# A change to a kernel

A Trainium2 kernel in raw Bass. Each change is traced through the code before it is run; then its result is given, and at the end why.

## The inputs

From the reference program:

~~~python
kernel_name = 'mk_vit_tower_d1_tok_img256_r4_a5154c'
~~~

The reference program's inputs, by name, type and shape:

~~~text
x: float32 [16, 1, 224, 224]
L0_tok_pe_w: float32 [64, 1, 4, 4]
L0_tok_pe_b: float32 [64]
L0_tok_pe_ng: float32 [64]
L0_tok_pe_nb: float32 [64]
L0_tok_n1g: float32 [2, 64]
L0_tok_n1b: float32 [2, 64]
L0_tok_qkv_w: float32 [2, 192, 64]
L0_tok_qkv_b: float32 [2, 192]
L0_tok_rpb: float32 [2, 169, 8]
L0_tok_proj_w: float32 [2, 64, 64]
L0_tok_proj_b: float32 [2, 64]
L0_tok_n2g: float32 [2, 64]
L0_tok_n2b: float32 [2, 64]
L0_tok_w1: float32 [2, 256, 64]
L0_tok_b1: float32 [2, 256]
L0_tok_w2: float32 [2, 64, 256]
L0_tok_b2: float32 [2, 64]
L0_attn_W_fused: float32 [195, 64]
L0_attn_W0: float32 [64, 256]
L0_attn_W1: float32 [256, 64]
L0_attn_P0: float32 [64, 256]
L0_attn_P1: float32 [256, 64]
L0_ffn_gate_w: float32 [64, 8]
L0_ffn_gate_b: float32 [8]
L0_ffn_w1: float32 [8, 64, 256]
L0_ffn_b1: float32 [8, 256]
L0_ffn_w2: float32 [8, 256, 64]
L0_ffn_b2: float32 [8, 64]
~~~

## The kernel

This version passes the check below. Parts that the changes do not touch are left out, as marked.

~~~python
from contextlib import ExitStack
import concourse.bass as bass
from concourse import mybir
F32 = mybir.dt.float32
I32 = mybir.dt.int32
ALU = mybir.AluOpType
ACT = mybir.ActivationFunctionType
AX = mybir.AxisListType
B = 16
C = 64
WS = 7
NW = 8
# ... lines 13 to 20 left out
P = 128
# ... lines 22 to 24 left out
HV = HD + 1
F = 4 * C
# ... lines 27 to 29 left out
CH = 16
CHUNKS = T // CH
QKV3 = 3 * C + 3
FS = P // B
FI = F // FS
# ... lines 35 to 37 left out
TILES = 4
SIZE = TILES * P
SETS = TOKENS // SIZE
# ... lines 41 to 46 left out
class Steps:
    def __init__(self, sem, per):
        self.sem, self.per, self.base, self.n = sem, per, 0, 0
    def start(self, group, done=0):
        self.base, self.n = group * self.per, done
    def did(self, instruction):
        instruction.then_inc(self.sem, 1)
        self.n += 1
    def wait(self, engine):
        engine.wait_ge(self.sem, self.base + self.n)
    def end(self):
        assert self.n == self.per, (self.n, self.per)
class Group:
    def __init__(self, half, odd):
        self.half, self.odd, self.g = half, odd, half * 2 + odd
    def on(self, by):
        return Group(self.half + (self.odd + by) // 2, (self.odd + by) % 2)
# ... lines 64 to 67 left out
def after(engine, sem, value):
    if not isinstance(value, int) or value > 0:
        engine.wait_ge(sem, value)
def settle(engine):
    engine.nop(nofuse=True)
def ones_row(ap):
    return ap[C:C + 1]
def tokens(ap, half):
    return ap.rearrange("(p w) t c -> w t p c", w=2)[half]
def swin_block(nc, k, V, src, dst):
    with ExitStack() as ctx:
        def sb(name, shape, dt=F32):
            return ctx.enter_context(nc.sbuf_tensor(f"{name}_{k}", shape, dt))
        def sem(name):
            return ctx.enter_context(nc.semaphore(f"{name}_{k}"))
# ... lines 83 to 122 left out
        for name in ("pe", "ln1", "ln2"):
            norms[name] = dict(
# ... lines 125 to 128 left out
                chain=Steps(sem(f"{name}_chain"), 9 if name == "pe" else 7), rstd_ready=sem(f"{name}_rstd"))
# ... lines 130 to 148 left out
        def fill_bias():
            first = k_rows[HALF:HALF + N, 0, 0, :, :]
            for u in range(2):
                for w in range(NW):
                    for low, rows in enumerate((k_rows, low_k_rows)[:k + 1]):
                        kind = 2 * low + (w == NW - 1)
                        out = rows[HALF:HALF + N, u, w, :, :]
                        if k and kind:
                            m = masks[HALF:HALF + N, kind - 1, :].unsqueeze(1).broadcast_to([N, NH, N])
                            nc.vector.tensor_tensor(out, first, m, ALU.add)
                        elif (u, w) != (0, 0):
                            nc.vector.tensor_copy(out, first)
        with nc.Block() as block:
            n_loads = 12 if k else 15
            @block.sync
            def _(sp):
# ... lines 165 to 172 left out
                load(b_down[:, :], V["b2"][k:k + 1, :].broadcast_to([P, C]))
# ... lines 174 to 180 left out
                if k == 0:
                    load(w_pe[0:PIX, :], V["pe_t"][:, :])
                    load(w_pe[PIX:PIX + 1, :], V["pe_b"].rearrange("(a c) -> a c", a=1))
                    load(pe_gain[:, :], V["pe_ng"].rearrange("(a c) -> a c", a=1).broadcast_to([P, C]))
                    sp.dma_start(pe_shift[:, :], V["pe_nb"].rearrange("(a c) -> a c", a=1).broadcast_to([P, C])).then_inc(loaded, 16)
                sp.wait_ge(prep_act, 1)
                for w in range(1):
                    for rq in range(WS):
                        for h in range(NH):
                            base = V["rpb_t"][k, h, :]
                            row0 = HALF + rq * WS
                            src_ap = bass.AP(tensor=base.tensor, offset=base.offset + 13 * rq,
# ... lines 193 to 218 left out
            def _(dve):
# ... lines 220 to 245 left out
                nc.vector.tensor_tensor(folded[:, 0:3 * C], ps_a[0:1, 0:3 * C], bias_in[:, 0:3 * C], ALU.add).then_inc(prep, 1)
                nc.vector.tensor_tensor(folded[:, 3 * C:], ps_c[0:1, 0:F], bias_in[:, 3 * C:], ALU.add).then_inc(prep, 1)
# ... lines 248 to 259 left out
        def norm_stats(eng, name, group, x):
# ... lines 261 to 263 left out
            c.did(nc.vector.tensor_reduce(T["s"][:, :], x, AX.X, ALU.add))
# ... lines 265 to 267 left out
            c.did(nc.vector.tensor_tensor(T["xc"][:, :, :], x, T["m"][:, :].unsqueeze(2).broadcast_to([P, PAIRS, C]), ALU.subtract))
# ... lines 269 to 271 left out
            c.did(nc.vector.tensor_reduce(T["ss"][:, :], T["sq"][:, :, :], AX.X, ALU.add))
            c.wait(eng)
            c.did(nc.vector.tensor_scalar(T["var"][:, :], T["ss"][:, :], 1.0 / C, EPS, ALU.mult, ALU.add))
        def norm_apply(eng, name, group, affine=False):
# ... lines 276 to 280 left out
            c.did(nc.vector.tensor_tensor(out, T["xc"][:, :, :], T["rstd"][:, :].unsqueeze(2).broadcast_to([P, PAIRS, C]), ALU.mult))
            if affine:
                c.wait(eng)
                c.did(nc.vector.tensor_tensor(out, out, pe_gain[:, :].unsqueeze(1).broadcast_to([P, PAIRS, C]), ALU.mult))
# ... lines 285 to 287 left out
                c.did(nc.vector.tensor_tensor(xa[:, group.odd, :, :], out, pe_shift[:, :].unsqueeze(1).broadcast_to([P, PAIRS, C]), ALU.add))
            c.end()
        def rsqrt(eng, name, g):
            T = norms[name]
            eng.wait_ge(T["chain"].sem, g * T["chain"].per + 6)
            nc.gpsimd.tensor_tensor(T["rstd"][:, :], T["var"][:, :], neghalf[:, :], ALU.pow).then_inc(T["rstd_ready"], 1)
        PE_N, LN_N = norms["pe"]["chain"].per, 7
        def x_present(eng, group):
            if k == 0:
                eng.wait_ge(norms["pe"]["chain"].sem, group.g * PE_N + PE_N)
            else:
                eng.wait_ge(x_in[group.odd], group.half * 32 + 32)
        def rows_of(group):
            return low_k_rows if k and group.low else k_rows
        def sync_load(sp, group):
            g, u = group.g, group.odd
            if k == 0:
                after(sp, xp_psum, g - 1)
                sp.dma_start(patches[0:PIX, u, :, 0:N],
                             src[:, bass.ds(g, 1), :, :].rearrange("x g w t -> x (g w) t")).then_inc(x_in[u], 16)
            else:
                after(sp, norms["ln1"]["chain"].sem, (g - 2) * LN_N + LN_N)
                settle(sp)
                after(sp, xr_ready, g - 1)
                for half in range(2):
                    sp.dma_start(xa[HALF * half:HALF * half + N, u, :, :],
                                 tokens(src[bass.ds(g, 1)].rearrange("g w t c -> (g w) t c"), half)).then_inc(x_in[u], 16)
        def sync_store(sp, group):
            g, u = group.g, group.odd
            sp.wait_ge(out_ready, g + 1)
            for half in range(2):
                sp.dma_start(tokens(dst[bass.ds(g, 1)].rearrange("g w t c -> (g w) t c"), half),
                             xo[HALF * half:HALF * half + N, u, :, :]).then_inc(stored[u], 16)
        def pe_patch(pe, group):
            g, u = group.g, group.odd
            pe.wait_ge(x_in[u], group.half * 16 + 16)
            after(pe, v_ready, g - 1)
            if isinstance(g, int) and g == 1:
# ... lines 326 to 330 left out
        def pe_transpose(pe, out, x):
            settle(pe)
# ... lines 333 to 335 left out
        def pe_xt(pe, group):
# ... lines 337 to 339 left out
            if k == 0 and not (isinstance(g, int) and g + 1 >= GROUPS):
# ... lines 341 to 351 left out
        def pe_scores(pe, group, p):
# ... lines 353 to 358 left out
            for half in range(2):
                w = 2 * p + half
                i = nc.tensor.matmul(ps_s[p % 2][HALF * half:HALF * half + HALF, 0:KEYS],
# ... lines 362 to 373 left out
        def pe_pv(pe, group, p):
# ... lines 375 to 379 left out
            for half in range(2):
                for hp in range(NH // 2):
                    at = (p * 4 + hp) * 2 * HV
                    i = nc.tensor.matmul(ps_o[HALF * half:HALF * half + HALF, at:at + 2 * HV],
                                         probs_t[:, p % 2, hp, HALF * half:HALF * half + HALF],
                                         v_blk[:, u, 2 * p + half, hp, :], start=True, stop=True)
# ... lines 386 to 401 left out
        def pe_up(pe, group):
            pe.wait_ge(xt2_ready, group.g + 1)
            after(pe, out_ready, group.g)
            for f, bank in enumerate((ps_c, ps_d)):
# ... lines 406 to 444 left out
        def act_gelu(act, group):
            g = group.g
            after(act, y_psum, g)
            for f, bank in enumerate((ps_c, ps_d)):
# ... lines 449 to 459 left out
        def dve_shift(dve, group, p):
# ... lines 461 to 463 left out
            nc.vector.tensor_reduce(row_max[:, p % 2, :], s, AX.X, ALU.max).then_inc(max_ready, 1)
            after(dve, p_psum, g * 4 + (p - 1))
            dve.wait_ge(max_ready, g * 4 + (p + 1))
            nc.vector.tensor_tensor(probs[:, p % 2, :, 0:N], s, row_max[:, p % 2, :].unsqueeze(2).broadcast_to([P, NH, N]),
                                    ALU.subtract).then_inc(shifted, 1)
        def dve_v(dve, group):
# ... lines 470 to 474 left out
            for half in range(2):
                rows = v[HALF * half:HALF * half + HALF]
                nc.vector.tensor_copy(blk[0:HALF, half, :, :, 0:HD], rows[:, :, 0:NH:2, :])
                i = nc.vector.tensor_copy(blk[HALF:P, half, :, :, HV:HV + HD], rows[:, :, 1:NH:2, :])
            i.then_inc(v_ready, 1)
        def dve_oa(dve, group):
# ... lines 481 to 483 left out
            nc.vector.reciprocal(rec[:, :].unsqueeze(2), o[:, :, HD:HV]).then_inc(rec_ready, 1)
            dve.wait_ge(rec_ready, g + 1)
            after(dve, ot_psum, g)
            nc.vector.tensor_tensor(oa[:, :, :].rearrange("p a (h d) -> p (a h) d", d=HD), o[:, :, 0:HD],
                                    rec[:, :].unsqueeze(2).broadcast_to([P, PAIRS * NH, HD]), ALU.mult).then_inc(oa_ready, 1)
        def dve_x1(dve, group):
# ... lines 490 to 493 left out
            nc.vector.tensor_tensor(x1[:, u, :, :], xr[:, u, :, :], ps_d[:, 0:PAIRS * C].rearrange("p (a c) -> p a c", a=PAIRS),
                                    ALU.add).then_inc(x1_ready, 1)
# ... lines 496 to 500 left out
        def dve_out(dve, group):
            g, u = group.g, group.odd
            dve.wait_ge(y_psum, g + 1)
            after(dve, stored[u], group.half * 32)
            dve.wait_ge(x1b_ready, g + 1)
            nc.vector.tensor_tensor(xo[:, u, :, :], x1b[:, u, :, :], ps_c[:, 0:PAIRS * C].rearrange("p (a c) -> p a c", a=PAIRS),
                                    ALU.add).then_inc(out_ready, 1)
        def pool_residual(pool, group):
            x_present(pool, group)
            after(pool, x1_ready, group.g - 1)
            settle(pool)
            nc.gpsimd.tensor_copy(xr[:, group.odd, :, :], xa[:, group.odd, :, :]).then_inc(xr_ready, 1)
        def pool_x1b(pool, group):
# ... lines 514 to 516 left out
            settle(pool)
            nc.gpsimd.tensor_tensor(x1b[:, u, :, :], x1[:, u, :, :],
                                    b_down[:, :].unsqueeze(1).broadcast_to([P, PAIRS, C]), ALU.add).then_inc(x1b_ready, 1)
        def pool_keys(pool, group, part):
            g, u = group.g, group.odd
            if part == 0:
                pool.wait_ge(qk_ready, g * 2 + 2)
                after(pool, s_psum, g * 4 - 4)
                settle(pool)
            windows = slice(part * NW // 2, (part + 1) * NW // 2)
# ... lines 527 to 531 left out
        def steps(eng, step):
            def one(group, low):
                def do(piece, by, *rest):
                    other = group.on(by)
                    if isinstance(other.g, int):
# ... lines 537 to 543 left out
            def run(first, last, low=False):
                with eng.Fori(first // 2, last // 2) as i:
                    one(Group(i, 0), low)
                    one(Group(i, 1), low)
            def peel(first, last):
                for g in range(first, last):
# ... lines 550 to 642 left out
                    do(rstd("ln2"), -1)
                    do(pool_residual, 1)
                    if k == 0:
                        do(rstd("pe"), 3)
                    do(pool_x1b, -1)
                steps(pool, step)
def fast_weights(nc, V, x, scratch):
    with ExitStack() as ctx:
        def sb(name, shape, dt=F32):
            return ctx.enter_context(nc.sbuf_tensor("f_" + name, shape, dt))
        def sem(name):
            return ctx.enter_context(nc.semaphore("f_" + name))
        ps_t, ps_p0, ps_p1, ps_pred, ps_out, ps_flag = [
            ctx.enter_context(nc.psum_tensor(f"f_bank{i}", [P, 512], F32)) for i in range(6)]
        ps_p = [ps_p0, ps_p1]
        w_f = sb("w_f", [C, QKV3])
        ident = sb("ident", [P, P])
        same_image = sb("same_image", [P, P])
        ones = sb("ones", [P, P])
        neghalf = sb("neghalf", [P, 4])
        st = [sb(n, [P, FI, C]) for n in ("s0", "m0", "s1", "m1")]
        s0, m0, s1, m1 = st
        wp = sb("wp", [P, 2, FI, C])
        xs = sb("xs", [P, 2, C])
        xc = sb("xc", [P, 2, C])
        sq = sb("sq", [P, 2, 2 * C])
        small = sb("small", [P, 8, 4])
        xn = sb("xn", [P, 2, C])
        xnt = sb("xnt", [C, 2 * P])
        sg = sb("sg", [P, 2, QKV3])
        pr = sb("pr", [P, 2, QKV3])
        rows = sb("rows", [P, CH, QKV3])
        res = sb("res", [P, CH, C])
# ... lines 676 to 681 stand in the diff
        h, sig, act_, om, ds, da, dhs, h2, sig2, a2 = [sb(n, [P, FI]) for n in
                                                    ("h", "sig", "act", "om", "ds", "da", "dhs", "h2", "sig2", "a2")]
        pred, dp, dps, o_row = [sb(n, [P, C]) for n in ("pred", "dp", "dps", "o_row")]
        nz = sb("nz", [P, 8])
        flag = sb("flag", [P, 1], I32)
        loaded, prep, flag_ready = sem("loaded"), sem("prep"), sem("flag_ready")
        x_in, rows_in, kept, saved = sem("x_in"), sem("rows_in"), sem("kept"), sem("saved")
# ... lines 689 to 697 stand in the diff
        flag_psum, now_ready = sem("flag_psum"), sem("now_ready")
        flag_step = Steps(sem("flag_step"), 6)
        with nc.Block() as block:
            @block.sync
            def _(sp):
                sp.dma_start(w_f[:, :], V["w_fused_t"]).then_inc(loaded, 16)
                for j, (a, b) in enumerate((("W0_t", "P0_t"), ("W1", "P1"))):
                    for t, n in ((st[2 * j], a), (wp[:, j], b)):
                        src = V[n].rearrange("(s f) c -> s (f c)", s=FS).unsqueeze(0).broadcast_to([B, FS, FI * C])
                        sp.dma_start(t[:, :, :].rearrange("p f c -> p (f c)") , src).then_inc(loaded, 16)
            @block.gpsimd
            def _(pool):
                nc.gpsimd.memset(ident[:, :], 0.0).then_inc(prep, 1)
                nc.gpsimd.memset(same_image[:, :], 1.0).then_inc(prep, 1)
                nc.gpsimd.memset(neghalf[:, :], -0.5).then_inc(prep, 1)
                nc.gpsimd.memset(ones[:, :], 1.0).then_inc(prep, 1)
                pool.wait_ge(prep, 4)
                nc.gpsimd.affine_select(out=ident[:, :], in_=ident[:, :], compare_op=ALU.not_equal, fill=1.0,
                                        base=0, pattern=[[-1, P]], channel_multiplier=1).then_inc(prep, 1)
                blocks = same_image[:, :].rearrange("p (b s) -> p b s", s=FS)
                nc.gpsimd.affine_select(out=blocks, in_=blocks, compare_op=ALU.is_ge, fill=0.0, base=0,
                                        pattern=[[-FS, B], [0, FS]], channel_multiplier=1).then_inc(prep, 1)
                pool.wait_ge(prep, 6)
                nc.gpsimd.affine_select(out=blocks, in_=blocks, compare_op=ALU.is_ge, fill=0.0, base=FS - 1,
                                        pattern=[[FS, B], [0, FS]], channel_multiplier=-1).then_inc(prep, 1)
# ... lines 723 to 729 stand in the diff
                nc.vector.tensor_tensor(s1[:, :, :], s1[:, :, :], wp[:, 1], ALU.add)
        def chunks(eng, chunk, skipped=None):
            with eng.Fori(0, CHUNKS) as i:
                eng.wait_ge(flag_ready, i + 1)
                settle(eng)
                live = eng.value_load(flag[0:1, 0:1], min_val=0, max_val=P)
                with eng.If(live > 0):
                    chunk(eng, i)
                with eng.Else():
                    if skipped:
                        skipped(eng)
                    else:
                        eng.nop()
        def in_chunk(eng, i, step):
            def pair(t):
                for u in range(2):
                    step(i * CH + (t + u), t + u, u)
            pair(0)
            settle(eng)
            with eng.Fori(1, CH // 2 - 1) as half:
# ... lines 750 to 761 stand in the diff
                def chunk(sp, i):
                    at = i * CH
                    for j in range(2):
                        sp.dma_start(xs[:, j, :], x[:, bass.ds(at + 8 * j, 8), :]).then_inc(x_in, 16)
                    sp.wait_ge(row_ready, i + 1)
                    for j in range(2):
                        sp.dma_start(scratch[:, 8 * j:8 * j + 8, :], pr[:, j, :]).then_inc(kept, 16)
                    sp.wait_ge(kept, i * 32 + 32)
                    sp.dma_start(rows[:, :, :].rearrange("p t c -> p (t c)"),
# ... lines 771 to 777 stand in the diff
                    settle(sp)
                chunks(sp, chunk)
            @block.tensor
            def _(pe):
                def chunk(pe, i):
                    pe.wait_ge(pre.sem, i * pre.per + 7)
                    settle(pe)
                    for j in range(2):
                        nc.tensor.transpose(ps_t[0:C, j * P:(j + 1) * P], xn[:, j, :], ident[:, :]).then_inc(xt_psum, 1)
                    pe.wait_ge(xt_ready, i + 1)
                    settle(pe)
                    for j in range(2):
# ... lines 790 to 803 stand in the diff
                    nc.tensor.matmul(ps_flag[:, 0:1], ones[:, :], nz[:, 4:5], start=True, stop=True).then_inc(flag_psum, 1)
                chunks(pe, chunk)
            @block.scalar
            def _(act):
                def chunk(act, i):
                    act.wait_ge(xt_psum, i * 2 + 2)
                    nc.scalar.copy(xnt[:, :], ps_t[0:C, 0:2 * P]).then_inc(xt_ready, 1)
                    act.wait_ge(p_psum, i * 2 + 2)
                    for j in range(2):
                        nc.scalar.activation(sg[:, j, 0:3 * C], ps_p[j][:, 0:3 * C], ACT.Sigmoid).then_inc(sg_ready, 1)
                        nc.scalar.activation(pr[:, j, 3 * C:3 * C + 1], ps_p[j][:, 3 * C:3 * C + 1], ACT.Sigmoid, scale=-1.0).then_inc(sg_ready, 1)
                        nc.scalar.activation(pr[:, j, 3 * C + 1:QKV3], ps_p[j][:, 3 * C + 1:QKV3], ACT.Sigmoid).then_inc(sg_ready, 1)
                    act.wait_ge(rows_in, i * 32 + 32)
                    def row(t, u):
                        nc.scalar.copy(now[:, u, :], rows[:, bass.ds(t, 1), :].rearrange("p t c -> p (t c)")).then_inc(now_ready, 1)
                    def step(n, t, u):
# ... lines 820 to 825 stand in the diff
                        if u is not None and not (isinstance(t, int) and t + 1 >= CH):
                            row(t + 1, 1 - u)
                    row(0, 0)
                    in_chunk(act, i, step)
                chunks(act, chunk)
            @block.vector
            def _(dve):
                tt, ts, red = nc.vector.tensor_tensor, nc.vector.tensor_scalar, nc.vector.tensor_reduce
                def norms(c, i):
                    def pair(ap):
                        return ap.unsqueeze(2).broadcast_to([P, 2, C])
                    c.start(i)
                    dve.wait_ge(x_in, i * 32 + 32)
                    c.did(red(small[:, 0, 0:2], xs[:, :, :], AX.X, ALU.add))
                    c.wait(dve)
                    c.did(ts(small[:, 1, 0:2], small[:, 0, 0:2], 1.0 / C, None, ALU.mult))
                    c.wait(dve)
                    c.did(tt(xc[:, :, :], xs[:, :, :], pair(small[:, 1, 0:2]), ALU.subtract))
                    c.wait(dve)
                    c.did(tt(sq[:, :, 0:C], xc[:, :, :], xc[:, :, :], ALU.mult))
                    c.wait(dve)
                    c.did(red(small[:, 2, 0:2], sq[:, :, 0:C], AX.X, ALU.add))
                    c.wait(dve)
                    c.did(ts(small[:, 3, 0:2], small[:, 2, 0:2], 1.0 / C, EPS, ALU.mult, ALU.add))
                    dve.wait_ge(rs_ready, i * 2 + 1)
                    c.did(tt(xn[:, :, :], xc[:, :, :], pair(small[:, 4, 0:2]), ALU.mult))
                    dve.wait_ge(sg_ready, i * 6 + 6)
                    for j in range(2):
                        c.did(tt(pr[:, j, 0:3 * C], ps_p[j][:, 0:3 * C], sg[:, j, 0:3 * C], ALU.mult))
                    c.wait(dve)
                    c.did(tt(sq[:, :, :], pr[:, :, 0:2 * C], pr[:, :, 0:2 * C], ALU.mult))
                    c.wait(dve)
                    c.did(red(small[:, 5, 0:4], sq[:, :, :].rearrange("p j (a c) -> p (j a) c", a=2), AX.X, ALU.add))
                    c.did(ts(pr[:, :, 2 * C:3 * C], pr[:, :, 2 * C:3 * C], 2.0 / C, None, ALU.mult))
                    c.did(ts(pr[:, :, 3 * C + 1:3 * C + 2], pr[:, :, 3 * C + 1:3 * C + 2], -2.0 * LR, None, ALU.mult))
                    dve.wait_ge(rs_ready, i * 2 + 2)
                    c.did(ts(small[:, 7, 0:4], small[:, 6, 0:4], L2_LIMIT, None, ALU.min))
                    c.wait(dve)
                    for j in range(2):
                        v = pr[:, j, 0:2 * C].rearrange("p (a c) -> p a c", a=2)
                        c.did(tt(v, v, small[:, 7, 2 * j:2 * j + 2].unsqueeze(2).broadcast_to([P, 2, C]), ALU.mult))
                    c.end()
                    c.wait(dve)
                    nc.vector.tensor_copy(nz[:, 6:7], pr[:, 0, 0:1]).then_inc(row_ready, 1)
                stt = nc.vector.scalar_tensor_tensor
                def step(n, t, u):
                    c, a = learn, answer
                    if u is not None:
                        kk, v = (now[:, u, j * C:(j + 1) * C] for j in (1, 2))
                        keep, theta, eta = (now[:, u, 3 * C + j:3 * C + j + 1] for j in range(3))
                        c.start(n)
                        dve.wait_ge(now_ready, n + 1)
# ... lines 878 to 886 stand in the diff
                                     act_[:, part].unsqueeze(2).broadcast_to([P, 8, C]), ALU.mult))
                    if has_last(t):
# ... lines 889 to 897 stand in the diff
                        c.did(ts(dps[:, :], dp[:, :], theta, None, ALU.mult))
                        c.did(tt(prod_a[:, :, :], s1[:, :, :], wide(dp[:, :], 1), ALU.mult))
                    if has_last(t):
                        dve.wait_ge(gate2_ready, n)
                        a.did(tt(a2[:, :], h2[:, :], sig2[:, :], ALU.mult))
                    if u is not None:
                        c.wait(dve)
                        c.did(red(da[:, :], prod_a[:, :, :], AX.X, ALU.add))
                        c.wait(dve)
# ... lines 907 to 931 stand in the diff
                    settle(dve)
                    in_chunk(dve, i, step)
# ... lines 934 to 939 stand in the diff
                    c.did(red(nz[:, 4:5], nz[:, 0:4], AX.X, ALU.max))
                    dve.wait_ge(flag_psum, i + 1)
                    dve.wait_ge(saved, i * 16 + 16)
                    c.did(nc.vector.tensor_copy(nz[:, 5:6], ps_flag[:, 0:1]))
                    c.end()
                    c.wait(dve)
                    nc.vector.tensor_copy(flag[:, :], nz[:, 5:6]).then_inc(flag_ready, 1)
                chunks(dve, chunk, lambda dve: dve.sem_inc(flag_ready, 1))
            @block.gpsimd
            def _(pool):
                def chunk(pool, i):
                    pool.wait_ge(pre.sem, i * pre.per + 6)
                    nc.gpsimd.tensor_tensor(small[:, 4, 0:2], small[:, 3, 0:2], neghalf[:, 0:2], ALU.pow).then_inc(rs_ready, 1)
                    pool.wait_ge(pre.sem, i * pre.per + 11)
                    nc.gpsimd.tensor_tensor(small[:, 6, 0:4], small[:, 5, 0:4], neghalf[:, 0:4], ALU.pow).then_inc(rs_ready, 1)
                    def step(n, t, u):
                        at = n * learn.per
                        if u is not None:
                            pool.wait_ge(learn.sem, at + ACT_AT)
                            settle(pool)
                            nc.gpsimd.tensor_scalar(om[:, :], sig[:, :], -1.0, 1.0, ALU.mult, ALU.add).then_inc(pool_ds, 1)
                            pool.wait_ge(pool_ds, n * 2 + 1)
                            nc.gpsimd.tensor_tensor(ds[:, :], om[:, :], act_[:, :], ALU.mult).then_inc(pool_ds, 1)
                            pool.wait_ge(pool_ds, n * 2 + 2)
# ... lines 964 to 973 stand in the diff
                    in_chunk(pool, i, step)
                chunks(pool, chunk)
def experts(nc, V, x, out):
    with ExitStack() as ctx:
        def sb(name, shape, dt=F32):
            return ctx.enter_context(nc.sbuf_tensor("e_" + name, shape, dt))
        def sem(name):
            return ctx.enter_context(nc.semaphore("e_" + name))
        banks = [ctx.enter_context(nc.psum_tensor(f"e_bank{i}", [P, 512], F32)) for i in range(8)]
        ps_t, ps_small, ps_choice, ps_h0, ps_h1, ps_h2, ps_y0, ps_y1 = banks
        ps_h, ps_y = [ps_h0, ps_h1, ps_h2], [ps_y0, ps_y1]
        ps_logit, ps_cum, ps_tot = (ps_small[:, j * TILES * E:(j + 1) * TILES * E].rearrange("p (t e) -> p t e", e=E)
                                    for j in range(3))
        w1 = sb("w1", [P, E, F])
        w2 = sb("w2", [P, E, 2, C])
        b2 = sb("b2", [P, C])
        w_gate = sb("w_gate", [C, E])
        b_gate = sb("b_gate", [1, E])
        ones1 = sb("ones1", [1, P])
        ident = sb("ident", [P, P])
        upto = sb("upto", [P, P])
        ones = sb("ones", [P, P])
        rank = sb("rank", [P, TILES, E])
        neghalf = sb("neghalf", [P, TILES])
        xg = sb("xg", [P, 2, TILES, C])
        xr = sb("xr", [P, 2, TILES, C])
        xc, sq, xn = sb("xc", [P, TILES, C]), sb("sq", [P, TILES, C]), sb("xn", [P, TILES, C])
        s, m, ss, var, rstd = [sb(n, [P, TILES]) for n in ("s", "m", "ss", "var", "rstd")]
        xt = sb("xt", [P, 2, SIZE])
        top, low, first, total, share, pos, kept = [sb(n, [P, TILES]) for n in
                                                    ("top", "low", "first", "total", "share", "pos", "kept")]
        z, ez, eq, choice, place = [sb(n, [P, TILES, E]) for n in ("z", "ez", "eq", "choice", "place")]
        before = sb("before", [P, TILES + 1, E])
# ... lines 1007 to 1010 left out
        res = sb("res", [P, 2, TILES, C])
        loaded, prep, zeroed = sem("loaded"), sem("prep"), sem("zeroed")
        x_in, stored = [sem("x_in0"), sem("x_in1")], [sem("stored0"), sem("stored1")]
        ln = Steps(sem("ln"), 7)
        pick = Steps(sem("pick"), 17)
        end = Steps(sem("end"), 7)
# ... lines 1017 to 1023 left out
        with nc.Block() as block:
            @block.sync
            def _(sp):
# ... lines 1027 to 1033 left out
                load(w1[K1 - 1:K1, :, :], V["moe_b1"].unsqueeze(0))
# ... lines 1035 to 1063 left out
        def tiles(ap, g):
            return ap[bass.ds(g, 1)].rearrange("g t p c -> p (g t) c")
        x_t = x.rearrange("b t c -> (b t) c").rearrange("(g t p) c -> g t p c", t=TILES, p=P)
        out_t = out.rearrange("b t c -> (b t) c").rearrange("(g t p) c -> g t p c", t=TILES, p=P)
        def on_tiles(ap, n):
            return ap.unsqueeze(2).broadcast_to([P, TILES, n])
        def sync_load(sp, group):
            u = group.odd
            after(sp, ln.sem, (group.g - 2) * ln.per + ln.per)
            settle(sp)
            after(sp, xr_ready, group.g - 1)
            settle(sp)
            sp.dma_start(xg[:, u, :, :], tiles(x_t, group.g)).then_inc(x_in[u], 16)
        def sync_store(sp, group):
            u = group.odd
            sp.wait_ge(end.sem, group.g * end.per + end.per)
            settle(sp)
            sp.dma_start(tiles(out_t, group.g), res[:, u, :, :]).then_inc(stored[u], 16)
        def pe_xt(pe, group):
            pe.wait_ge(ln.sem, group.g * ln.per + ln.per)
            settle(pe)
# ... lines 1085 to 1087 left out
        def pe_logits(pe, group):
            pe.wait_ge(xt_ready, group.g + 1)
            after(pe, pick.sem, (group.g - 1) * pick.per + pick.per)
            settle(pe)
# ... lines 1092 to 1095 left out
        def pe_choice(pe, group):
            g = group.g
            pe.wait_ge(pick.sem, g * pick.per + 6)
            after(pe, choice_ready, g)
            settle(pe)
# ... lines 1101 to 1106 left out
        def pe_hidden(pe, group, n):
            g, u = group.g, group.odd
            e, half = n // 2, n % 2
# ... lines 1110 to 1113 left out
            nc.tensor.matmul(ps_h[n % 3][:, :], w1[:, e, half * P:(half + 1) * P], xt[:, u, :], start=True, stop=True).then_inc(h_psum, 1)
        def relu_of(eng, group, n):
            g = group.g
            if n < 0:
                if isinstance(g, int) and g == 0:
# ... lines 1119 to 1121 left out
        def pe_out(pe, group, n):
            g, u = group.g, group.odd
            e, half = n // 2, n % 2
            if n == 0:
                after(pe, end.sem, (g - 2) * end.per + end.per)
# ... lines 1127 to 1130 left out
            for t in range(TILES):
                i = nc.tensor.matmul(ps_y[u][:, t * C:(t + 1) * C], hid[:, n % 3, t * P:(t + 1) * P], w2[:, e, half, :],
# ... lines 1133 to 1146 left out
        def act_exp(act, group):
            act.wait_ge(pick.sem, group.g * pick.per + 2)
# ... lines 1149 to 1152 left out
        tt, ts, red = nc.vector.tensor_tensor, nc.vector.tensor_scalar, nc.vector.tensor_reduce
        def dve_norm(dve, group):
            u, g, c = group.odd, group.g, ln
            c.start(g)
            dve.wait_ge(x_in[u], group.half * 16 + 16)
            c.did(red(s[:, :], xg[:, u, :, :], AX.X, ALU.add))
# ... lines 1159 to 1161 left out
            c.did(tt(xc[:, :, :], xg[:, u, :, :], on_tiles(m[:, :], C), ALU.subtract))
            c.wait(dve)
            c.did(tt(sq[:, :, :], xc[:, :, :], xc[:, :, :], ALU.mult))
            c.wait(dve)
            c.did(red(ss[:, :], sq[:, :, :], AX.X, ALU.add))
            c.wait(dve)
            c.did(ts(var[:, :], ss[:, :], 1.0 / C, EPS, ALU.mult, ALU.add))
            dve.wait_ge(rstd_ready, g + 1)
            after(dve, xt_psum, g)
            c.did(tt(xn[:, :, :], xc[:, :, :], on_tiles(rstd[:, :], C), ALU.mult))
            c.end()
        def dve_choose(dve, group):
# ... lines 1174 to 1176 left out
            c.did(red(top[:, :], ps_logit, AX.X, ALU.max))
            c.wait(dve)
            c.did(tt(z[:, :, :], ps_logit, on_tiles(top[:, :], E), ALU.subtract))
# ... lines 1180 to 1182 left out
            c.did(tt(eq[:, :, :], eq[:, :, :], rank[:, :, :], ALU.mult))
            c.wait(dve)
            c.did(red(first[:, :], eq[:, :, :], AX.X, ALU.max))
            c.wait(dve)
            after(dve, count_psum, g)
            c.did(tt(choice[:, :, :], eq[:, :, :], on_tiles(first[:, :], E), ALU.is_equal))
            dve.wait_ge(ez_ready, g + 1)
            c.did(red(total[:, :], ez[:, :, :], AX.X, ALU.add))
            c.wait(dve)
            c.did(nc.vector.reciprocal(share[:, :], total[:, :]))
        def dve_count(dve, group):
# ... lines 1194 to 1197 left out
            for t in range(TILES):
                c.did(tt(before[:, t + 1, :], before[:, t, :], ps_tot[:, t, :], ALU.add))
                c.wait(dve)
            c.did(tt(place[:, :, :], before[:, 0:TILES, :], ps_cum, ALU.add))
            c.wait(dve)
            c.did(tt(place[:, :, :], place[:, :, :], choice[:, :, :], ALU.mult))
            c.wait(dve)
            c.did(red(pos[:, :], place[:, :, :], AX.X, ALU.add))
# ... lines 1206 to 1209 left out
            c.end()
        def dve_end(dve, group):
            g, u, c = group.g, group.odd, end
            c.start(g)
            dve.wait_ge(hid_used, g * UNITS + UNITS)
            dve.wait_ge(pick.sem, g * pick.per + pick.per)
            c.did(tt(y[:, :, :], ps_y[u][:, 0:TILES * C].rearrange("p (t c) -> p t c", t=TILES),
# ... lines 1217 to 1222 left out
            c.did(tt(over[:, :, :], over[:, :, :], under[:, :, :], ALU.add))
            c.wait(dve)
            settle(dve)
            c.did(nc.vector.copy_predicated(over[:, :, :], finite[:, :, :], y[:, :, :]))
            c.wait(dve)
            after(dve, stored[u], group.half * 16)
            dve.wait_ge(xr_ready, g + 1)
            c.did(tt(res[:, u, :, :], over[:, :, :], xr[:, u, :, :], ALU.add))
            c.end()
        def pool_rstd(pool, group):
            u = group.odd
            pool.wait_ge(ln.sem, group.g * ln.per + 6)
            nc.gpsimd.tensor_tensor(rstd[:, :], var[:, :], neghalf[:, :], ALU.pow).then_inc(rstd_ready, 1)
            pool.wait_ge(x_in[u], group.half * 16 + 16)
            after(pool, end.sem, (group.g - 2) * end.per + end.per)
            settle(pool)
            nc.gpsimd.tensor_copy(xr[:, u, :, :], xg[:, u, :, :]).then_inc(xr_ready, 1)
        def steps(eng, step, a_only, c_only):
# ... lines 1241 to 1246 left out
            last = Group(SETS // 2 - 1, 1)
            step(eng, last, False, True)
            c_only(eng, last)
# ... lines 1250 to 1318 left out
def shift_windows(nc, src, dst):
# ... lines 1320 to 1322 left out
    left, right = slice(0, KEEP * C), slice(KEEP * C, WS * C)
    old_left, old_right = slice(SHIFT * C, WS * C), slice(0, SHIFT * C)
    last = NW - 1
    def image(b):
        o, up, lo = (a[bass.ds(b, 1)].rearrange(f"z {s} -> (z {t}) {u}") for a, s, t, u in (
            (old, "h w r x", "h", "w r x"), (upper, "h w r x", "h", "w r x"), (lower, "w r x", "w", "r x")))
        moves = []
        for rows, old_rows, down in ((slice(0, KEEP), slice(SHIFT, WS), 0), (slice(KEEP, WS), slice(0, SHIFT), 1)):
            h, h_last = slice(down, last + down), last if not down else 0
            moves += [(up[:, :, rows, left].rearrange("h w r x -> (h w) r x"),
                       o[h, :, old_rows, old_left].rearrange("h w r x -> (h w) r x")),
                      (up[:, last, rows, right], o[h, 0, old_rows, old_right]),
                      (lo[:, rows, left], o[h_last, :, old_rows, old_left]),
                      (lo[0:last, rows, right], o[h_last, 1:NW, old_rows, old_right]),
                      (lo[last, rows, right], o[h_last, 0, old_rows, old_right])]
            moves += [(up[:, 0:last, rows.start + r, right], o[h, 1:NW, old_rows.start + r, old_right])
# ... lines 1339 to 1341 left out
def unshift_windows(nc, src, dst):
# ... lines 1343 to 1345 left out
    left, right = slice(0, KEEP * C), slice(KEEP * C, WS * C)
    last = NW - 1
    inner = slice(SHIFT, SIDE - KEEP)
    edge = slice((SIDE - KEEP) * C, SIDE * C)
    wrapped = slice(0, SHIFT * C)
    def image(b):
        im, up, lo = (a[bass.ds(b, 1)].rearrange(f"z {s} -> (z {t}) {u}") for a, s, t, u in (
            (img, "i x", "i", "x"), (upper, "h w r x", "h", "w r x"), (lower, "w r x", "w", "r x")))
        mid = im[inner].rearrange("(h r) x -> h r x", r=WS)
        moves = [(mid[:, :, edge], up[:, last, :, left]), (mid[:, :, wrapped], up[:, last, :, right])]
        moves += [(mid[:, r, SHIFT * C:(SIDE - KEEP) * C].rearrange("h (w x) -> h w x", w=last), up[:, 0:last, r, :])
                  for r in range(WS)]
        for rows, at in ((slice(0, KEEP), slice(SIDE - KEEP, SIDE)), (slice(KEEP, WS), slice(0, SHIFT))):
            moves += [(im[at, SHIFT * C:(SIDE - KEEP) * C].rearrange("r (w x) -> r w x", w=last),
                       lo[0:last, rows, :].rearrange("w r x -> r w x")),
                      (im[at, edge], lo[last, rows, left]), (im[at, wrapped], lo[last, rows, right])]
        return moves
    move_images(nc, "unshift", image)
def move_images(nc, name, image):
    with nc.semaphore(name + "_0") as s0, nc.semaphore(name + "_1") as s1, nc.Block() as block:
        def half(eng, sem, first):
# ... lines 1367 to 1372 left out
        def _(sp):
            half(sp, s0, 0)
        @block.scalar
        def _(act):
            half(act, s1, B // 2)
def vit_tower(nc, V, out):
# ... lines 1379 to 1387 left out
    fast_weights(nc, V, x, dram("rows_kept", [B, CH, QKV3]))
    experts(nc, V, x, out)
def kernel(**inputs):
# ... lines 1391 to 1399 left out
    cuts = (slice(0, -WS), slice(-WS, -SHIFT), slice(-SHIFT, None))
    for i, rows in enumerate(cuts):
        for j, cols in enumerate(cuts):
# ... lines 1403 to 1425 left out
~~~

## The check

Each version is built for the chip and then run in the instruction-level simulator with its race detector on. The run must end, and the outputs must be finite and agree with the reference within bounds. A version can fail by a data race, a semaphore race, a deadlock, NaN or inf, wrong values, a read of memory that it has not written, or a refusal by the build. The simulator fills memory that was never written with NaN and refuses most reads of bytes that still belong to an earlier tile.

## Change 1, to the kernel above

~~~diff
--- before.py
+++ after.py
@@ -676,6 +676,7 @@
         now = sb("now", [P, 2, QKV3])
         prod_a = sb("prod_a", [P, FI, C])
         prod_b = sb("prod_b", [P, FI, C])
+        em1 = sb("em1", [P, FI, C])
         prod_e = sb("prod_e", [P, FI, C])
         prod_f = sb("prod_f", [P, FI, C])
         prod_g = sb("prod_g", [P, FI, C])
@@ -689,9 +690,11 @@
         pre = Steps(sem("pre"), 16)
         xt_psum, xt_ready, p_psum = sem("xt_psum"), sem("xt_ready"), sem("p_psum")
         sg_ready, rs_ready, row_ready = sem("sg_ready"), sem("rs_ready"), sem("row_ready")
-        learn = Steps(sem("learn"), 18)
-        answer = Steps(sem("answer"), 4)
-        H_AT, ACT_AT, B_AT, DPS_AT, S0_AT, H2_AT, A2_AT = 2, 3, 4, 10, 16, 1, 2
+        learn = Steps(sem("learn"), 17)
+        answer = Steps(sem("answer"), 2)
+        added = Steps(sem("added"), 2)
+        H_AT, ACT_AT, B_AT, DPS_AT, DHS_AT, S0_AT, H2_AT, A2_AT = 2, 3, 4, 10, 13, 17, 1, 2
+        s1_ready, em1_ready, m1_ready, outer_ready = sem("s1_ready"), sem("em1_ready"), sem("m1_ready"), sem("outer_ready")
         gate_ready, ds_ready, e_ready, pred_psum = sem("gate_ready"), sem("ds_ready"), sem("e_ready"), sem("pred_psum")
         f_ready, g_ready, gate2_ready, out_psum = sem("f_ready"), sem("g_ready"), sem("gate2_ready"), sem("out_psum")
         pool_ds = sem("pool_ds")
@@ -723,7 +726,7 @@
             @block.vector
             def _(dve):
                 nc.vector.memset(m0[:, :, :], 0.0)
-                nc.vector.memset(m1[:, :, :], 0.0)
+                nc.vector.memset(m1[:, :, :], 0.0).then_inc(m1_ready, 1)
                 nc.vector.memset(flag[:, :], 1).then_inc(flag_ready, 1)
                 dve.wait_ge(loaded, 16 * 5)
                 nc.vector.tensor_tensor(s0[:, :, :], s0[:, :, :], wp[:, 0], ALU.add)
@@ -750,12 +753,12 @@
                 pair(half * 2)
             pair(CH - 2)
             step(i * CH + CH, CH, None)
-        def has_last(t):
-            return not isinstance(t, int) or t > 0
+        def has_last(t, by=1):
+            return not isinstance(t, int) or t >= by
         def wide(ap, axis):
             return ap.unsqueeze(axis).broadcast_to([P, FI, C])
-        def eights(ap):
-            return [ap[:, 8 * j:8 * j + 8, :].rearrange("p f c -> p (f c)") for j in range(FI // 8)]
+        def fours(ap):
+            return [ap[:, 4 * j:4 * j + 4, :].rearrange("p f c -> p (f c)") for j in range(FI // 4)]
         with nc.Block() as block:
             @block.sync
             def _(sp):
@@ -771,7 +774,7 @@
                                  scratch.rearrange("b t c -> b (t c)").unsqueeze(1).broadcast_to([B, FS, CH * QKV3])).then_inc(rows_in, 16)
                     sp.dma_start(res[:, :, :].rearrange("p t c -> p (t c)"),
                                  x[:, bass.ds(at, CH), :].rearrange("b t c -> b (t c)").unsqueeze(1).broadcast_to([B, FS, CH * C])).then_inc(rows_in, 16)
-                    sp.wait_ge(answer.sem, (i * CH + CH) * answer.per)
+                    sp.wait_ge(added.sem, (i * CH + CH) * added.per)
                     sp.dma_start(x[:, bass.ds(at, CH), :].rearrange("b t c -> b (t c)"),
                                  res[0:P:FS, :, :].rearrange("p t c -> p (t c)")).then_inc(saved, 16)
                     sp.wait_ge(saved, i * 16 + 16)
@@ -790,14 +793,15 @@
                         nc.tensor.matmul(ps_p[j][:, 0:QKV3], xnt[:, j * P:(j + 1) * P], w_f[:, :], start=True, stop=True).then_inc(p_psum, 1)
                     def step(n, t, u):
                         if u is not None:
-                            for j, e in enumerate(eights(prod_b)):
-                                pe.wait_ge(learn.sem, n * learn.per + (B_AT + j))
-                                last = nc.tensor.matmul(ps_pred[:, :], same_image[:, :], e, start=(j == 0), stop=(j == 3))
+                            for j, e in enumerate(fours(prod_b)):
+                                if j % 2 == 0:
+                                    pe.wait_ge(learn.sem, n * learn.per + (B_AT + j // 2))
+                                last = nc.tensor.matmul(ps_pred[:, 0:4 * C], same_image[:, :], e, start=(j == 0), stop=(j == 7))
                             last.then_inc(pred_psum, 1)
                         if has_last(t):
                             pe.wait_ge(g_ready, n)
-                            for j, e in enumerate(eights(prod_g)):
-                                last = nc.tensor.matmul(ps_out[:, :], same_image[:, :], e, start=(j == 0), stop=(j == 3))
+                            for j, e in enumerate(fours(prod_g)):
+                                last = nc.tensor.matmul(ps_out[:, 0:4 * C], same_image[:, :], e, start=(j == 0), stop=(j == 7))
                             last.then_inc(out_psum, 1)
                     in_chunk(pe, i, step)
                     pe.wait_ge(flag_step.sem, i * 6 + 5)
@@ -820,6 +824,8 @@
                         if u is not None:
                             act.wait_ge(learn.sem, n * learn.per + H_AT)
                             nc.scalar.activation(sig[:, :], h[:, :], ACT.Sigmoid).then_inc(gate_ready, 1)
+                            act.wait_ge(m1_ready, n + 1)
+                            nc.scalar.activation(em1[:, :, :], m1[:, :, :], ACT.Copy, scale=now[:, u, 3 * C + 2:3 * C + 3]).then_inc(em1_ready, 1)
                         if has_last(t):
                             act.wait_ge(answer.sem, (n - 1) * answer.per + H2_AT)
                             nc.scalar.activation(sig2[:, :], h2[:, :], ACT.Sigmoid).then_inc(gate2_ready, 1)
@@ -874,13 +880,24 @@
                         kk, v = (now[:, u, j * C:(j + 1) * C] for j in (1, 2))
                         keep, theta, eta = (now[:, u, 3 * C + j:3 * C + j + 1] for j in range(3))
                         c.start(n)
+                        if has_last(t):
+                            dve.wait_ge(learn.sem, n * learn.per)
                         dve.wait_ge(now_ready, n + 1)
                         c.did(tt(prod_a[:, :, :], s0[:, :, :], wide(kk, 1), ALU.mult))
                         c.wait(dve)
                         c.did(red(h[:, :], prod_a[:, :, :], AX.X, ALU.add))
+                    if has_last(t):
+                        dve.wait_ge(m1_ready, n + 1)
+                        if has_last(t, 2):
+                            dve.wait_ge(g_ready, n - 1)
+                        last = now[:, 1 - (u or 0), 3 * C:3 * C + 1]
+                        stt(out=s1[:, :, :], in0=s1[:, :, :], scalar=last, in1=m1[:, :, :], op0=ALU.mult, op1=ALU.add).then_inc(s1_ready, 1)
+                    if u is not None:
                         dve.wait_ge(gate_ready, n + 1)
                         c.did(tt(act_[:, :], h[:, :], sig[:, :], ALU.mult))
                         c.wait(dve)
+                        if has_last(t):
+                            dve.wait_ge(s1_ready, n)
                         for j in range(4):
                             part = slice(8 * j, 8 * j + 8)
                             c.did(tt(prod_b[:, part, :], s1[:, part, :],
@@ -889,9 +906,11 @@
                         a.start(n - 1)
                         dve.wait_ge(f_ready, n)
                         a.did(red(h2[:, :], prod_f[:, :, :], AX.X, ALU.add))
+                    if has_last(t, 2):
+                        add_answer(n - 2, t - 2)
                     if u is not None:
                         dve.wait_ge(pred_psum, n + 1)
-                        c.did(red(pred[:, :], ps_pred[:, :].rearrange("p (f c) -> p c f", c=C), AX.X, ALU.add))
+                        c.did(red(pred[:, :], ps_pred[:, 0:4 * C].rearrange("p (f c) -> p c f", c=C), AX.X, ALU.add))
                         c.wait(dve)
                         c.did(stt(out=dp[:, :], in0=pred[:, :], scalar=2.0 / C, in1=v, op0=ALU.mult, op1=ALU.subtract))
                         c.wait(dve)
@@ -907,25 +926,28 @@
                         dve.wait_ge(ds_ready, n + 1)
                         c.did(stt(out=dhs[:, :], in0=da[:, :], scalar=theta, in1=ds[:, :], op0=ALU.mult, op1=ALU.mult))
                         c.wait(dve)
-                        c.did(tt(prod_a[:, :, :], wide(dhs[:, :], 2), wide(kk, 1), ALU.mult))
+                        lo, hi = slice(0, FI // 2), slice(FI // 2, FI)
+                        c.did(tt(prod_a[:, lo, :], dhs[:, lo].unsqueeze(2).broadcast_to([P, FI // 2, C]),
+                                 kk.unsqueeze(1).broadcast_to([P, FI // 2, C]), ALU.mult))
                         c.wait(dve)
-                        c.did(stt(out=m0[:, :, :], in0=m0[:, :, :], scalar=eta, in1=prod_a[:, :, :], op0=ALU.mult, op1=ALU.add))
+                        for half in (lo, hi):
+                            if half is hi:
+                                dve.wait_ge(outer_ready, n + 1)
+                            c.did(stt(out=m0[:, half, :], in0=m0[:, half, :], scalar=eta, in1=prod_a[:, half, :], op0=ALU.mult, op1=ALU.add))
                         c.wait(dve)
                         c.did(stt(out=s0[:, :, :], in0=s0[:, :, :], scalar=keep, in1=m0[:, :, :], op0=ALU.mult, op1=ALU.add))
-                        dve.wait_ge(e_ready, n + 1)
-                        c.did(stt(out=m1[:, :, :], in0=m1[:, :, :], scalar=eta, in1=prod_e[:, :, :], op0=ALU.mult, op1=ALU.add))
-                        c.wait(dve)
-                        if has_last(t):
-                            dve.wait_ge(g_ready, n)
-                        c.did(stt(out=s1[:, :, :], in0=s1[:, :, :], scalar=keep, in1=m1[:, :, :], op0=ALU.mult, op1=ALU.add))
                         c.end()
-                    if has_last(t):
-                        dve.wait_ge(out_psum, n)
-                        a.did(red(o_row[:, :], ps_out[:, :].rearrange("p (f c) -> p c f", c=C), AX.X, ALU.add))
-                        a.wait(dve)
-                        r = res[:, bass.ds(t - 1, 1), :].rearrange("p t c -> p (t c)")
-                        a.did(tt(r, r, o_row[:, :], ALU.add))
-                        a.end()
+                    else:
+                        add_answer(n - 1, t - 1)
+                def add_answer(n, t):
+                    a = added
+                    a.start(n)
+                    dve.wait_ge(out_psum, n + 1)
+                    a.did(red(o_row[:, :], ps_out[:, 0:4 * C].rearrange("p (f c) -> p c f", c=C), AX.X, ALU.add))
+                    a.wait(dve)
+                    r = res[:, bass.ds(t, 1), :].rearrange("p t c -> p (t c)")
+                    a.did(tt(r, r, o_row[:, :], ALU.add))
+                    a.end()
                 def chunk(dve, i):
                     norms(pre, i)
                     dve.wait_ge(rows_in, i * 32 + 32)
@@ -934,6 +956,7 @@
                     c = flag_step
                     c.start(i)
                     dve.wait_ge(learn.sem, (i * CH + CH) * learn.per)
+                    dve.wait_ge(s1_ready, i * CH + CH)
                     for j, s in enumerate(st):
                         c.did(nc.vector.tensor_scalar(prod_a[:, :, :], s[:, :, :], 0.0, None, ALU.not_equal, ALU.max, accum_out=nz[:, j:j + 1]))
                         c.wait(dve)
@@ -964,10 +987,20 @@
                             nc.gpsimd.tensor_tensor(ds[:, :], ds[:, :], sig[:, :], ALU.add).then_inc(ds_ready, 1)
                             pool.wait_ge(learn.sem, at + DPS_AT)
                             nc.gpsimd.tensor_tensor(prod_e[:, :, :], wide(act_[:, :], 2), wide(dps[:, :], 1), ALU.mult).then_inc(e_ready, 1)
+                            pool.wait_ge(learn.sem, at + DHS_AT)
+                            kk = now[:, u, C:2 * C]
+                            nc.gpsimd.tensor_tensor(prod_a[:, FI // 2:, :], dhs[:, FI // 2:].unsqueeze(2).broadcast_to([P, FI // 2, C]),
+                                                    kk.unsqueeze(1).broadcast_to([P, FI // 2, C]), ALU.mult).then_inc(outer_ready, 1)
                         if has_last(t):
+                            pool.wait_ge(s1_ready, n)
+                            settle(pool)
                             pool.wait_ge(answer.sem, (n - 1) * answer.per + A2_AT)
                             nc.gpsimd.tensor_tensor(prod_g[:, :, :], s1[:, :, :], wide(a2[:, :], 2), ALU.mult).then_inc(g_ready, 1)
                         if u is not None:
+                            pool.wait_ge(e_ready, n + 1)
+                            settle(pool)
+                            pool.wait_ge(em1_ready, n + 1)
+                            nc.gpsimd.tensor_tensor(m1[:, :, :], em1[:, :, :], prod_e[:, :, :], ALU.add).then_inc(m1_ready, 1)
                             pool.wait_ge(learn.sem, at + S0_AT)
                             q = now[:, u, 0:C]
                             nc.gpsimd.tensor_tensor(prod_f[:, :, :], s0[:, :, :], wide(q, 1), ALU.mult).then_inc(f_ready, 1)
~~~

### Trace

1. The hunks in order.
- New SBUF buffer `em1` [P, 32, 64].
- `learn` goes from 18 to 17 and `answer` from 4 to 2. New `added` (2), new AT constants, and new semaphores `s1_ready`, `em1_ready`, `m1_ready`, `outer_ready`.
- The memset of `m1` increments `m1_ready`.
- `has_last` gets a distance, and `eights` becomes `fours`.
- SP waits on `added` before it stores `res`.
- PE issues 8 matmuls of 256 columns into `ps_pred` and `ps_out`.
- ACT computes `em1 = eta * m1`.
- DVE updates `s1` one step late. `add_answer` runs two tokens late. The `prod_a` outer product and `m0` are split in halves, and the `m1` update leaves DVE.
- The flag step waits for `s1_ready`.
- Pool writes the high half of `prod_a` and writes `m1`.

2. Do the counts agree? The increments of `learn` in a step are: `prod_a` 1, `h` 2, `act_` 3, `prod_b` 4 to 7, `pred` 8, `dp` 9, `dps` 10, `prod_a` 11, `da` 12, `dhs` 13, low outer 14, `m0` low 15, `m0` high 16, `s0` 17. This fits `DPS_AT` 10, `DHS_AT` 13, `S0_AT` 17 and per 17. `answer` has `h2` 1 and `a2` 2. `added` has two, and its `a.end()` holds.

3. `fours`: FI = 256/8 = 32, so there are eight slices of 4*64 = 256 columns. The waits at j = 0, 2, 4, 6 ask for counts 4, 5, 6, 7, and each `prod_b` part covers two slices. The stop flag is at j = 7. The reductions read `0:4 * C`, exactly the written columns. 256 fp32 is 1 KiB, inside one bank, and `ps_pred` and `ps_out` are separate banks.

4. `m1_ready` starts at 1. Pool raises it to n+2 in step n.
- n=0: ACT waits for 1.
- n=1: DVE and ACT wait for 2, which is pool's step 0.
- t=16 of chunk 0: DVE waits for 17, which is 1+16.
- Chunk 1, t=0, n=16: ACT waits for 17. At t=1, n=17, the wait is 18.

`s1_ready` is 1 at n=1 and 16 at t=16. It is 17 at chunk 1's t=1. The flag step asks for `i * CH + CH` = 16. Skipped chunks only occur after the flag has become zero, and the skip leaves the flag alone, so no later live chunk meets a lagging count.

5. Does the late `s1` update use the right keep? `last = now[:, 1 - (u or 0), 3 * C:3 * C + 1]`: at u=0 slot 1, at u=1 slot 0, at t=16 slot 1, which holds t=15. ACT overwrites slot 1-u in `row(t + 1, 1 - u)`, after `act.wait_ge(answer.sem, (n - 1) * answer.per + H2_AT)`. DVE issues that `h2` reduce after `dve.wait_ge(s1_ready, n)`, so keep has been read. At t=0 the slot's old contents were released by the previous chunk's flag step. Pool's reads of q and kk are behind `f_ready` and `outer_ready`, both passed by DVE before that reduce.

6. Who else touches `s1`? Pool's `prod_g` of step n-1 read it, and DVE waits `g_ready, n - 1` at t>=2. At t=1 the previous chunk's last `add_answer` waited for `out_psum`, which PE raised behind `g_ready`. The new `s1` is read by `prod_b` behind `s1_ready, n`, by pool behind `pool.wait_ge(s1_ready, n)`, and by the flag step behind its own wait. The read at learn 11 finished in its own step through `c.wait`.

7. `m1`: pool rewrites it in place of DVE. Its readers are DVE's `s1` update (pool waited for `s1_ready, n`) and ACT's `em1` (pool waited for `em1_ready, n + 1`). At t=0 the flag step's read was finished before `flag_ready`. ACT rewrites `em1` only after `m1_ready` from the add that read it. `prod_e` is waited for by `e_ready, n + 1`, which the Trainium skill's GPSIMD page calls for where cores could differ.

8. The wait on `e_ready` left DVE. Can `act_` or `dps` be overwritten while pool forms `prod_e`? At step n+1 DVE passes `m1_ready` n+2 before it writes `act_` (count 3). Pool's add follows `prod_e`, so that closes. `prod_e` is rewritten by pool only after learn 10 of step n+1, beyond the same wait.

9. `prod_a` halves: pool writes [16:32) after count 13. The `da` reduce (12) had completed, because DVE waited before `dhs`. DVE writes [0:16) meanwhile, disjoint free ranges. `m0` high waits `outer_ready, n + 1`. In step n+1 the full write of `prod_a` is behind `dve.wait_ge(learn.sem, n * learn.per)`, which includes both `m0` halves. At t=0 the flag chain has waited. `dhs` is rewritten a step after `outer_ready`.

10. `add_answer` timing. At t=2 it handles token 0 and at t=15 token 13. At t=16 it handles 14 and then, in the `else`, 15. That is 16 calls, and SP waits for 32 per chunk. Can PE overwrite `ps_out` before it is read? PE at step n waits `g_ready, n`, pool waits `answer` at `(n - 1) * 2 + 2`, and DVE issues `a2` after the first reduce of `add_answer(n - 2)` was waited for by `a.wait`. So the bank is free. At t=16 token 15 is read after `out_psum` n, which is what PE makes from `g_ready` n. `res` indices t-2 start at 0.

11. `o_row`: the final add of token 14 reads it, and token 15's reduce rewrites it with no wait on `added`. In between DVE waits for `out_psum`, which descends from `a2`, issued after that add. DVE's queue is strict FIFO, and `dve_v` in the kernel above already lets a last instruction's increment cover earlier ones. In middle steps the `learn` waits do the same.

12. `prod_g`, `a2`, `h2`, `sig2`. Pool rewrites `prod_g` after an `a2` that followed `out_psum` n-1, so PE has read the old one. `a2` is rewritten after `g_ready` n-1. `h2` and `sig2` are rewritten past the same wait. `prod_f` is rewritten after the `answer` wait, which follows the `h2` reduce.

13. Deadlock? At step n, DVE's waits before count 13 need pool's step n-1 (`m1_ready`, `g_ready`, `f_ready`), ACT's `now_ready` and sigmoid, PE's `out_psum` and `pred_psum`, and pool's `ds_ready`. `gate2_ready` needs ACT past `m1_ready` n+1, again pool's step n-1. Pool's outer product needs only 13. Its next two waits need `s1_ready` and `a2`, both issued by DVE before 13. Nothing points forward.

14. Legality. Pool's new operands are all SBUF fp32. ACT's Copy takes a [P, 1] scale, which the skill's ScalarE page allows for ACTIVATE in general. ACT wrote that `now` row itself, but its `learn` wait follows DVE's `now_ready`, so the value has landed. `em1` adds 8 KiB per partition to roughly 120 KiB. `add_answer` is defined before `chunk` runs. Lines 676 to 697 show the new names defined once.

15. Weighing: counts, slots and values agree from the first trip to the last. The riskiest new access is DVE's late read of keep in `now[:, 1 - u]` against ACT's next row copy. It is closed by `dve.wait_ge(s1_ready, n)` ahead of the `h2` reduce that ACT waits for. What remains is a small risk in the builder's treatment of the Copy scale or of extra register expressions. The forecast is a pass.

Verdict before the run: it passes the check (chance of passing: 85 in 100).

### Result

The version passed the check.

## Why change 1 passed

A near version failed with a data race:

~~~text
RaceCondition: Single-core race (core 0)
READ(f_s0) without proper synchronization with prior op WRITE(f_s0) which is DVE instruction #8959, but this READ is only synchronized with DVE instructions through #8958.
[cut]
~~~

From that version to this one:

~~~diff
--- before.py
+++ after.py
@@ -881,4 +881,6 @@
                         keep, theta, eta = (now[:, u, 3 * C + j:3 * C + j + 1] for j in range(3))
                         c.start(n)
+                        if has_last(t):
+                            dve.wait_ge(learn.sem, n * learn.per)
                         dve.wait_ge(now_ready, n + 1)
                         c.did(tt(prod_a[:, :, :], s0[:, :, :], wide(kk, 1), ALU.mult))
~~~

The easiest place to break is `s0` from one token to the next. In the passing kernel the `s0` update was `learn` increment 16 of 18. The `c.wait(dve)` after the `m1` update waited for 17, so it covered `s0`.

The change takes the `m1` and `s1` updates off the end of the step. `s0` becomes increment 17 of 17, followed by `c.end()` and no wait. The next step's `tt(prod_a[:, :, :], s0[:, :, :], wide(kk, 1), ALU.mult)` reads it on the same engine. `now_ready` comes from ACT's row copy and does not cover that write. The added `dve.wait_ge(learn.sem, n * learn.per)` asks for 17n, which includes it. At t = 0 of a later chunk, the flag step's `learn` wait covers it.

The near version lacks only that wait. Its message has `WRITE(f_s0)` as DVE #8959 and the read synchronized only through #8958. The reader is likely that multiply and #8958 likely the high `m0` half, which the last `c.wait` covered. Pool's `prod_f` read is not the likely one, since it waits for `S0_AT` = 17.

The rule comes from the message. The Trainium skill's VectorE page agrees that the DRAIN does not make a same-engine read after write safe. What the near version does on a chip is not run.

The trace in hindsight. The forecast was right. The deciding line appears only in step 9, which uses "`dve.wait_ge(learn.sem, n * learn.per)`" for `prod_a` and the `m0` halves. Those halves were already complete by the `c.wait` before the `s0` update, so the one write that needs the line, `s0`, is never traced from step to step. Step 15 ranks the keep slot as riskiest instead. Step 11 leans partly on what `dve_v` does in the kernel. The pass settles the simulator's view of that `o_row` reuse and the builder doubts of steps 14 and 15, but nothing about the chip. The SBUF total in step 14 is rounded: the printed buffers of `fast_weights` before the change come to about 117 KiB per partition.

To carry over. When trailing instructions of a loop step move to another engine or another step, check whether a wait that went with them also covered the result that is now last, and follow that result to its first read in the next step, even on the same engine.
